# Cross-engine ordering of the PSUM reads in the per-tile projection loop that opens the second layer

A Trainium2 kernel in raw Bass, reviewed for correctness before it was run.

## The reference

~~~python
import numpy as np
import jax
import jax.numpy as jnp
def _softmax(x, axis=-1):
    return jax.nn.softmax(x, axis=axis)
def _gelu(x):
    return jax.nn.gelu(x, approximate=True)
def _silu(x):
    return jax.nn.silu(x)
def _sigmoid(x):
    return jax.nn.sigmoid(x)
def _layernorm(x, axis=-1, eps=1e-05):
    m = jnp.mean(x, axis=axis, keepdims=True)
    v = jnp.var(x, axis=axis, keepdims=True)
    return (x - m) / jnp.sqrt(v + eps)
def _scatter_add(tgt, idx, src, axis=0):
    return tgt.at[idx].add(src)
def _segment_sum(src, seg, n):
    return jax.ops.segment_sum(src, seg, n)
kernel_name = 'mk_adj_preln_d2_adj_r2_f0a128'
def setup_inputs(seed: int=0):
    np.random.seed(seed)
    _w = jnp.asarray
    def _rec_inputs():
        import jax
        import jax.numpy as jnp
        _gk = jax.random.key(seed)
        x = -0.0005207 + 1.001 * jax.random.normal(jax.random.fold_in(_gk, 1), (3327, 256), jnp.float32)
        _a = jax.random.bernoulli(jax.random.fold_in(_gk, 2), 0.00961827, (3327, 3327))
        _a = jnp.logical_or(_a, jnp.eye(3327, dtype=bool))
        _af = _a.astype(jnp.float32)
        _af = _af * jax.random.uniform(jax.random.fold_in(_gk, 3), (3327, 3327), jnp.float32, 0.05, 1)
        adj = _af
        return (x, adj)
    x, adj = _rec_inputs()
    def _L0_gnn_setup():
        import jax, jax.numpy as jnp
        import numpy as np
        N, D_IN, D_ATTN, STEPS, P_NUC, TAU = (2048, 256, 64, 2, 0.9, 1.0)
        LN_EPS = 1e-05
        def _xavier(key, shape):
            fan_in, fan_out = (shape[-2], shape[-1])
            lim = np.sqrt(6.0 / (fan_in + fan_out))
            return jax.random.uniform(key, shape, jnp.float32, -lim, lim)
        def _adj_from_feats(Xa, W1, W2, W3):
            Q = Xa @ W1
            K = Xa @ W3
            logits = Q @ W2 @ K.T / TAU
            idx = jnp.argsort(-logits, axis=1)
            vals = jnp.take_along_axis(logits, idx, axis=1)
            csum = jnp.cumsum(jax.nn.softmax(vals, axis=1), axis=1)
            k_i = jnp.sum(csum < P_NUC, axis=1) + 1
            ranks = jnp.arange(logits.shape[1])[None, :]
            keep_sorted = ranks < k_i[:, None]
            inv = jnp.argsort(idx, axis=1)
            keep = jnp.take_along_axis(keep_sorted, inv, axis=1)
            masked = jnp.where(keep, logits, -jnp.inf)
            return jax.nn.softmax(masked, axis=1)
        key = jax.random.key(seed)
        ks = jax.random.split(key, 9)
        return {'X': jax.random.normal(ks[0], (N, D_IN), jnp.float32), 'S': jax.random.uniform(ks[1], (N, N), jnp.float32), 'W1': _xavier(ks[2], (D_IN, D_ATTN)), 'W2': _xavier(ks[3], (D_ATTN, D_ATTN)), 'W3': _xavier(ks[4], (D_IN, D_ATTN)), 'U1': _xavier(ks[5], (STEPS, D_IN, D_IN)), 'U2': _xavier(ks[6], (STEPS, D_IN, D_IN)), 'U3': _xavier(ks[7], (STEPS, D_IN, D_IN)), 'gamma': jnp.ones((D_IN,), jnp.float32), 'beta': jnp.zeros((D_IN,), jnp.float32)}
    _L0_gnn_all = _L0_gnn_setup()
    _L0_gnn_in = {k: v for k, v in _L0_gnn_all.items() if k in ('W1', 'W2', 'W3', 'U1', 'U2', 'U3', 'gamma', 'beta')}
    del _L0_gnn_all
    def _L1_gnn_setup():
        import jax, jax.numpy as jnp
        import numpy as np
        N = 3072
        D_IN = 256
        D_OUT = 256
        DENSITY = 0.005
        key = jax.random.key(seed)
        ks = jax.random.split(key, 12)
        x = jax.random.normal(ks[0], (N, D_IN), dtype=jnp.float32)
        adj_a = (jax.random.uniform(ks[1], (N, N)) < DENSITY).astype(jnp.float32)
        adj_b = (jax.random.uniform(ks[2], (N, N)) < DENSITY).astype(jnp.float32)
        W_sa = jax.random.normal(ks[3], (D_IN, D_OUT), dtype=jnp.float32) * (1.414 / np.sqrt(D_IN + D_OUT))
        a_sa = jax.random.normal(ks[4], (1, 2 * D_OUT), dtype=jnp.float32) * (1.414 / np.sqrt(1 + 2 * D_OUT))
        stdv = 1.0 / np.sqrt(D_OUT)
        W_gcnb = jax.random.uniform(ks[5], (D_IN, D_OUT), minval=-stdv, maxval=stdv, dtype=jnp.float32)
        b_gcnb = jax.random.uniform(ks[6], (D_OUT,), minval=-stdv, maxval=stdv, dtype=jnp.float32)
        s = 1.0 / np.sqrt(2 * D_IN)
        Wa = jax.random.uniform(ks[7], (1, 2 * D_IN), minval=-s, maxval=s, dtype=jnp.float32)
        ba = jax.random.uniform(ks[8], (1,), minval=-s, maxval=s, dtype=jnp.float32)
        Wb = jax.random.uniform(ks[9], (1, 2 * D_IN), minval=-s, maxval=s, dtype=jnp.float32)
        bb = jax.random.uniform(ks[10], (1,), minval=-s, maxval=s, dtype=jnp.float32)
        return {'x': x, 'adj_a': adj_a, 'adj_b': adj_b, 'W_sa': W_sa, 'a_sa': a_sa, 'W_gcnb': W_gcnb, 'b_gcnb': b_gcnb, 'Wa': Wa, 'ba': ba, 'Wb': Wb, 'bb': bb}
    _L1_gnn_all = _L1_gnn_setup()
    _L1_gnn_in = {k: v for k, v in _L1_gnn_all.items() if k in ('W_sa', 'a_sa', 'W_gcnb', 'b_gcnb', 'Wa', 'ba', 'Wb', 'bb')}
    del _L1_gnn_all
    return {'x': x, 'adj': adj, 'L0_gnn_W1': _L0_gnn_in['W1'], 'L0_gnn_W2': _L0_gnn_in['W2'], 'L0_gnn_W3': _L0_gnn_in['W3'], 'L0_gnn_U1': _L0_gnn_in['U1'], 'L0_gnn_U2': _L0_gnn_in['U2'], 'L0_gnn_U3': _L0_gnn_in['U3'], 'L0_gnn_gamma': _L0_gnn_in['gamma'], 'L0_gnn_beta': _L0_gnn_in['beta'], 'L1_gnn_W_sa': _L1_gnn_in['W_sa'], 'L1_gnn_a_sa': _L1_gnn_in['a_sa'], 'L1_gnn_W_gcnb': _L1_gnn_in['W_gcnb'], 'L1_gnn_b_gcnb': _L1_gnn_in['b_gcnb'], 'L1_gnn_Wa': _L1_gnn_in['Wa'], 'L1_gnn_ba': _L1_gnn_in['ba'], 'L1_gnn_Wb': _L1_gnn_in['Wb'], 'L1_gnn_bb': _L1_gnn_in['bb']}
def reference(x, adj, L0_gnn_W1, L0_gnn_W2, L0_gnn_W3, L0_gnn_U1, L0_gnn_U2, L0_gnn_U3, L0_gnn_gamma, L0_gnn_beta, L1_gnn_W_sa, L1_gnn_a_sa, L1_gnn_W_gcnb, L1_gnn_b_gcnb, L1_gnn_Wa, L1_gnn_ba, L1_gnn_Wb, L1_gnn_bb):
    import jax
    import jax.numpy as jnp
    def _L0_gnn_ref(X, S, W1, W2, W3, U1, U2, U3, gamma, beta):
        import jax, jax.numpy as jnp
        import numpy as np
        N, D_IN, D_ATTN, STEPS, P_NUC, TAU = (2048, 256, 64, 2, 0.9, 1.0)
        LN_EPS = 1e-05
        def _xavier(key, shape):
            fan_in, fan_out = (shape[-2], shape[-1])
            lim = np.sqrt(6.0 / (fan_in + fan_out))
            return jax.random.uniform(key, shape, jnp.float32, -lim, lim)
        def _adj_from_feats(Xa, W1, W2, W3):
            Q = Xa @ W1
            K = Xa @ W3
            logits = Q @ W2 @ K.T / TAU
            idx = jnp.argsort(-logits, axis=1)
            vals = jnp.take_along_axis(logits, idx, axis=1)
            csum = jnp.cumsum(jax.nn.softmax(vals, axis=1), axis=1)
            k_i = jnp.sum(csum < P_NUC, axis=1) + 1
            ranks = jnp.arange(logits.shape[1])[None, :]
            keep_sorted = ranks < k_i[:, None]
            inv = jnp.argsort(idx, axis=1)
            keep = jnp.take_along_axis(keep_sorted, inv, axis=1)
            masked = jnp.where(keep, logits, -jnp.inf)
            return jax.nn.softmax(masked, axis=1)
        n = X.shape[0]
        S = S + jnp.eye(n, dtype=X.dtype)
        Rf = S / jnp.clip(S.sum(axis=1, keepdims=True), 1e-12)
        Rb = S / jnp.clip(S.sum(axis=0), 1e-12)[:, None]
        Xf, Xb, Xa = (X, X, X)
        Z = jnp.zeros_like(X)
        for s in range(STEPS):
            A = _adj_from_feats(Xa, W1, W2, W3)
            Xf = Rf @ Xf
            Xb = Rb @ Xb
            Xa = A @ Xa
            Z = Z + (Xf @ U1[s] + Xb @ U2[s] + Xa @ U3[s])
        Y = X + Z
        mu = Y.mean(axis=-1, keepdims=True)
        var = Y.var(axis=-1, keepdims=True)
        return (Y - mu) / jnp.sqrt(var + LN_EPS) * gamma + beta
    def _L1_gnn_ref(x, adj_a, adj_b, W_sa, a_sa, W_gcnb, b_gcnb, Wa, ba, Wb, bb):
        import jax, jax.numpy as jnp
        import numpy as np
        N = 3072
        D_IN = 256
        D_OUT = 256
        DENSITY = 0.005
        type_sum_a = adj_a @ x
        type_sum_b = adj_b @ x
        attn_a = jax.nn.sigmoid(jnp.concatenate([type_sum_a, x], axis=1) @ Wa.T + ba)
        attn_b = jax.nn.sigmoid(jnp.concatenate([type_sum_b, x], axis=1) @ Wb.T + bb)
        h = x @ W_sa
        Hd = h.shape[1]
        s_left = h @ a_sa[0, :Hd]
        s_right = h @ a_sa[0, Hd:]
        scores = s_left[:, None] + s_right[None, :]
        e = jnp.where(adj_a != 0, jnp.exp(-jax.nn.leaky_relu(scores, 0.01)), 0.0)
        attn = e / (jnp.sum(e, axis=1, keepdims=True) + 1e-05)
        x_a = attn @ h
        x_b = adj_b @ (x @ W_gcnb) + b_gcnb
        return jax.nn.sigmoid(attn_a * x_a + attn_b * x_b)
    h = jnp.maximum(_layernorm(x, axis=-1), 0.0)
    x = x + _L0_gnn_ref(h, adj, L0_gnn_W1, L0_gnn_W2, L0_gnn_W3, L0_gnn_U1, L0_gnn_U2, L0_gnn_U3, L0_gnn_gamma, L0_gnn_beta)
    h = jnp.maximum(_layernorm(x, axis=-1), 0.0)
    x = x + _L1_gnn_ref(h, adj, adj, L1_gnn_W_sa, L1_gnn_a_sa, L1_gnn_W_gcnb, L1_gnn_b_gcnb, L1_gnn_Wa, L1_gnn_ba, L1_gnn_Wb, L1_gnn_bb)
    return x
_drawn_inputs = setup_inputs
def setup_inputs(seed=0):
    import zlib
    import numpy as np
    out = dict(_drawn_inputs(seed))
    spreads = {'L0_gnn_gamma': (1.0, 0.2), 'L0_gnn_beta': (0.0, 0.1)}
    factors = {'L1_gnn_W_sa': 23.228, 'L1_gnn_a_sa': 54.537, 'L1_gnn_b_gcnb': 40.064, 'L1_gnn_Wa': 29.264}
    for name, (base, spread) in spreads.items():
        noise = np.random.default_rng([zlib.crc32(name.encode()), seed]).standard_normal(out[name].shape)
        drawn = base * np.exp(spread * noise) if base else spread * noise
        out[name] = jnp.asarray(drawn.astype(out[name].dtype))
    for name, factor in factors.items():
        out[name] = (out[name] * factor).astype(out[name].dtype)
    return out
~~~

## The kernel before

This version failed with a data race:

~~~text
PsumBankConflict: PSUM bank conflict (core 0): Activation READ(bank_s) and the earlier DVE READ(bank_s) both use PSUM bank 6, partitions 0-31, and nothing orders them: the earlier instruction is DVE instruction #4191 and engine Activation is only synchronized with DVE instructions through #4189. Two engines may not access one 2048-byte PSUM bank within the same 32-partition quadrant at the same time, reads included and whether or not their bytes overlap (here partitions 0-127 on DVE and 0-127 on Activation): the bank is one single-ported RAM per partition and the hardware does not arbitrate. On trn2 the NEFF runs to completion and NRT reports TRAINIUM_NC_ERROR_TYPE_PSUM_COLLISION (NRT_EXEC_COMPLETED_WITH_ERR, code 1004), a colliding read can return corrupted data and a colliding Activation or DVE write is mostly dropped; measured for every pairing of a PE write, an Activation read or write and a DVE read or write in one block, clean across quadrants and across banks. Order the two with a semaphore wait, or put them on different banks. (neuron-cc's scheduler fences such pairs, in a pass concourse does not run; Tile serializes the accesses to each PSUM bank.)
[cut]
~~~

~~~python
from contextlib import ExitStack
import numpy as np
import concourse.bass as bass
from concourse import mybir
F32 = mybir.dt.float32
U8 = mybir.dt.uint8
I32 = mybir.dt.int32
ALU = mybir.AluOpType
ACT = mybir.ActivationFunctionType
AX = mybir.AxisListType.X
P = 128
N = 3327
NT = -(-N // P)
NP = NT * P
D = 256
DA = 64
W = D + 2
HALF = NT // 2
LC = 512
NL = -(-N // LC)
AC = -(-NT // 4)
PAIRS = NT // 2
P_NUC = 0.9
LN_EPS = 1e-5
CLIP = 1e-12
FLOOR = (1.0 - P_NUC) * 0.999 / N
SPAN = 1.01 / FLOOR
FAST_STEPS = (8, 12)
EXACT_STEPS = 24
EXACT_ROUNDS = 4
SLACK = 4e-6
def chunk_base(step):
    return (NT, NT + 8 * NT, NT + 18 * NT)[step]
def build(nc, x, adj_t, adj_n, w1t, w2, w3, u_all, wh, wg, rows, gate_bias, out):
    V = nc.vector
    with ExitStack() as ctx:
        def sb(name, shape, dt=F32):
            return ctx.enter_context(nc.sbuf_tensor(name, shape, dt))
        def ps(name, shape):
            return ctx.enter_context(nc.psum_tensor(name, shape, F32))
        def sem(name):
            return ctx.enter_context(nc.semaphore(name))
        xs = sb("xs", [P, NT * W])
        fb = sb("fb", [P, NT * 2 * D])
        xa = sb("xa", [P, NT * W])
        kq = [sb(f"kq{s}", [P, NP]) for s in range(2)]
        e_buf = [sb(f"e{i}", [P, NP]) for i in range(2)]
        a_buf = sb("a_buf", [P, NP])
        ring = sb("ring", [P, 2, HALF * P])
        tr = [sb(f"tr{i}", [P, 4 * P]) for i in range(2)]
        junk = sb("junk", [P, NP], U8)
        stage = sb("stage", [P, 6 * D])
        ident = sb("ident", [P, P])
        ones = sb("ones", [P, P])
        diag = sb("diag", [P, P])
        wqk = sb("wqk", [P, 2 * P])
        w1t_sb = sb("w1t_sb", [DA, D])
        w2_sb = sb("w2_sb", [DA, DA])
        q_st = [sb(f"q_st{i}", [DA, P]) for i in range(2)]
        neg_max = [sb(f"neg_max{i}", [P, 1]) for i in range(2)]
        z = [sb(f"z{i}", [P, 1]) for i in range(2)]
        inv_kept = [sb(f"inv_kept{i}", [P, 1]) for i in range(2)]
        inv_sum = sb("inv_sum", [P, 2])
        inv_sums = sb("inv_sums", [P, 2 * NT])
        tgt = sb("tgt", [P, 2])
        lo = sb("lo", [P, 1])
        hi = sb("hi", [P, 1])
        mid = sb("mid", [P, 1])
        wid = sb("wid", [P, 1])
        inc = sb("inc", [P, 1])
        mass = sb("mass", [P, 1])
        above = sb("above", [P, 1])
        top8 = sb("top8", [P, 8])
        cum8 = sb("cum8", [P, 8])
        tau = sb("tau", [P, 1])
        kept = sb("kept", [P, 1])
        bad = sb("bad", [P, 2])
        flag = sb("flag", [P, 32])
        flag_t = sb("flag_t", [P, 32])
        flag_i = sb("flag_i", [P, 1], I32)
        bst = sb("bst", [P, 6])
        mv = sb("mv", [P, 2])
        mvs = sb("mvs", [P, 2 * NT])
        std = sb("std", [P, NT])
        rstd = sb("rstd", [P, NT])
        shift = sb("shift", [P, NT])
        n_sr = sb("n_sr", [P, NT])
        n_s = sb("n_s", [P, 2])
        hb = sb("hb", [P, 2 * NT])
        gate = sb("gate", [P, 4])
        den = sb("den", [P, 1])
        gb_sb = sb("gb_sb", [P, 2])
        x1 = fb[:, 0:NT * D]
        slb = fb[:, NT * D:NT * D + NP]
        hh = xa
        u_sb = kq[0][:, 0:6 * 2 * D]
        flat_ring = ring[:, :, :].rearrange("p a b -> p (a b)")
        wh_sb = flat_ring[:, 0:2 * W]
        wg_sb = flat_ring[:, 2 * W:4 * W]
        rows_sb = flat_ring[:, 4 * W:4 * W + 5 * D]
        gamma, beta, a_left, a_right, b_gcn = (rows_sb[:, i * D:(i + 1) * D] for i in range(5))
        ts_st = stage[:, 0:D]
        h_st = stage[:, D:2 * D]
        work = stage[:, 2 * D:3 * D]
        work2 = stage[:, 3 * D:4 * D]
        out_st = [stage[:, 4 * D:5 * D], stage[:, 5 * D:6 * D]]
        bank_l = [ps(f"bank_l{i}", [P, LC]) for i in range(3)]
        bank_t = [ps(f"bank_t{i}", [P, LC]) for i in range(2)]
        bank_xa = ps("bank_xa", [P, LC])
        bank_s = ps("bank_s", [P, LC])
        bank_m = ps("bank_m", [P, LC])
        x_in = sem("x_in")
        w_in = sem("w_in")
        wqk_in = sem("wqk_in")
        u_in = sem("u_in")
        late_in = sem("late_in")
        const_ready = sem("const_ready")
        stats_ready = sem("stats_ready")
        std_ready = sem("std_ready")
        rstd_ready = sem("rstd_ready")
        h_ready = sem("h_ready")
        w12_done = sem("w12_done")
        w12_ready = sem("w12_ready")
        tr_done = sem("tr_done")
        tr_ready = sem("tr_ready")
        tr_used = sem("tr_used")
        kq_ready = sem("kq_ready")
        q_in = [sem(f"q_in{i}") for i in range(2)]
        l_done = sem("l_done")
        l_copied = sem("l_copied")
        max_ready = sem("max_ready")
        exp_ready = sem("exp_ready")
        a_ready = sem("a_ready")
        xa_ready = sem("xa_ready")
        adj_in = [sem(f"adj_in{i}") for i in range(2)]
        adj_used = sem("adj_used")
        inv_ready = sem("inv_ready")
        s_ready = sem("s_ready")
        y_ready = sem("y_ready")
        hh_read = sem("hh_read")
        diag_ready = sem("diag_ready")
        sl_done = sem("sl_done")
        sl_ready = sem("sl_ready")
        hh_ready = sem("hh_ready")
        full_in = [sem(f"full_in{i}") for i in range(2)]
        score_ready = sem("score_ready")
        score_exp = sem("score_exp")
        et_ready = sem("et_ready")
        ts_done = sem("ts_done")
        ts_ready = sem("ts_ready")
        att_done = sem("att_done")
        gate_arg = sem("gate_arg")
        gate_exp = sem("gate_exp")
        comb_ready = sem("comb_ready")
        comb_exp = sem("comb_exp")
        out_ready = sem("out_ready")
        out_sent = [sem(f"out_sent{i}") for i in range(2)]
        block = ctx.enter_context(nc.Block())
        def steps(eng, iteration):
            iteration(0, 0, True, False)
            with eng.Fori(0, PAIRS - 1) as pr:
                iteration(2 * pr + 1, 1, True, True)
                iteration(2 * pr + 2, 0, True, True)
            iteration(NT - 1, 1, True, True)
            iteration(NT, 0, False, True)
        @block.sync
        def _(sp):
            sp.dma_start(x1, x).then_inc(x_in, 16)
            sp.dma_start(w1t_sb[:, :], w1t).then_inc(w_in, 16)
            sp.dma_start(w2_sb[:, :], w2).then_inc(w_in, 16)
            for c in range(2):
                sp.dma_start(wqk[:, c * P:c * P + DA], w3[c * P:(c + 1) * P, :]).then_inc(wqk_in, 16)
            def load_q(step, k, par):
                sp.dma_start(q_st[par][:, :], kq[step][DA:P, bass.ds(k * P, P)]).then_inc(q_in[par], 16)
            def load_adj(src, k, half, piece):
                sp.wait_ge(adj_used, piece + 1)
                sp.dma_start(ring[:, half, :], src[bass.ds(2 * k + half, 1), :, :].rearrange(
                    "a p n -> (a p) n")).then_inc(adj_in[half], 16)
            def pieces(step, k):
                if step == 0:
                    for j, src in enumerate((adj_t, adj_t, adj_n, adj_n)):
                        load_adj(src, k, j % 2, 4 * k + j)
                else:
                    for half in range(2):
                        load_adj(adj_t, k, half, 4 * NT + 2 * k + half)
            for step in range(2):
                sp.wait_ge(kq_ready, (step + 1) * NT)
                load_q(step, 0, 0)
                load_q(step, 1, 1)
                if step == 1:
                    sp.wait_ge(l_done, NL * NT)
                    sp.dma_start(u_sb, u_all).then_inc(u_in, 16)
                with sp.Fori(0, PAIRS - 1) as pr:
                    for u in range(2):
                        pieces(step, 2 * pr + u)
                        sp.wait_ge(l_done, NL * (step * NT + 2 * pr + u + 1))
                        load_q(step, 2 * pr + u + 2, u)
                for u in range(2):
                    pieces(step, NT - 2 + u)
            sp.wait_ge(adj_used, 6 * NT + 2)
            sp.wait_ge(y_ready, NT)
            sp.dma_start(wh_sb, wh).then_inc(late_in, 16)
            sp.dma_start(wg_sb, wg).then_inc(late_in, 16)
            sp.dma_start(rows_sb, rows).then_inc(late_in, 16)
            sp.dma_start(gb_sb[:, :], gate_bias).then_inc(late_in, 16)
            sp.dma_start(x1, x).then_inc(x_in, 16)
            def load_full(k, par):
                for half in range(2):
                    sp.dma_start(e_buf[par][:, half * HALF * P:(half + 1) * HALF * P],
                                 adj_t[bass.ds(2 * k + half, 1), :, :].rearrange("a p n -> (a p) n")
                                 ).then_inc(full_in[par], 16)
            def store(k, par):
                sp.wait_ge(out_ready, k + 1)
                sp.dma_start(out[bass.ds(k * P, P), :], out_st[par]).then_inc(out_sent[par], 16)
            sp.wait_ge(a_ready, 2 * NT)
            sp.wait_ge(tr_ready, chunk_base(2) + 2)
            load_full(0, 0)
            load_full(1, 1)
            with sp.Fori(0, PAIRS - 1) as pr:
                for u in range(2):
                    sp.wait_ge(et_ready, 2 * pr + u + 1)
                    sp.wait_ge(ts_done, 2 * pr + u + 1)
                    load_full(2 * pr + u + 2, u)
                    store(2 * pr + u, u)
            store(NT - 2, 0)
            sp.wait_ge(out_ready, NT)
            sp.dma_start(out[(NT - 1) * P:N, :], out_st[1][0:N - (NT - 1) * P, :]).then_inc(out_sent[1], 16)
            for u in range(2):
                sp.wait_ge(out_sent[u], 16 * PAIRS)
        @block.gpsimd
        def _(pool):
            nc.gpsimd.memset(ident[:, :], 0.0)
            nc.gpsimd.memset(ones[:, :], 1.0)
            nc.gpsimd.memset(flag[:, :], 0.0)
            for e in e_buf:
                nc.gpsimd.memset(e[:, N:NP], 0.0)
            for rows_with_ones in (xs, xa):
                cols = rows_with_ones[:, :].rearrange("p (k w) -> p k w", w=W)
                nc.gpsimd.memset(cols[:, :, D:W], 1.0)
            pool.drain()
            nc.gpsimd.affine_select(out=ident[:, :], in_=ident[:, :], compare_op=ALU.not_equal, fill=1.0,
                                    base=0, pattern=[[-1, P]], channel_multiplier=1)
            pool.drain().then_inc(const_ready, 1)
        @block.tensor
        def _(pe):
            mm = nc.tensor.matmul
            pe.sem_inc(adj_used, 2)
            pe.sem_inc(tr_used, 2)
            pe.sem_inc(att_done, 2)
            pe.wait_ge(const_ready, 1)
            pe.wait_ge(w_in, 32)
            for c in range(2):
                last = mm(bank_m[:, c * DA:(c + 1) * DA], w1t_sb[:, c * P:(c + 1) * P], w2_sb[:, :],
                          start=True, stop=True)
            last.then_inc(w12_done, 1)
            pe.wait_ge(w12_ready, 1)
            pe.wait_ge(wqk_in, 32)
            def transpose_chunk(g, par, blocks):
                pe.wait_ge(tr_ready, g + 1)
                for b, source in enumerate(blocks):
                    last = nc.tensor.transpose(bank_t[par][:, b * P:(b + 1) * P], source, ident[:, :])
                last.then_inc(tr_done, 1)
            def use_chunk(g, par, products):
                pe.wait_ge(tr_ready, g + 3)
                for o, b, other, start, stop in products:
                    last = mm(o, tr[par][:, b * P:(b + 1) * P], other, start=start, stop=stop)
                last.then_inc(tr_used, 1)
            def two_blocks(rows):
                return rows[:, 0:P], rows[:, P:2 * P]
            def project_kq(g, par, m):
                pe.wait_ge(tr_ready, g + 3)
                pe.wait_ge(kq_ready, m)
                for c in range(2):
                    last = mm(bank_m[:, 0:P], wqk[:, c * P:(c + 1) * P], tr[par][:, c * P:(c + 1) * P],
                              start=(c == 0), stop=(c == 1))
                last.then_inc(tr_used, 1)
            with pe.Fori(0, PAIRS) as pr:
                for u in range(2):
                    pe.wait_ge(h_ready, 2 * pr + u + 1)
                    transpose_chunk(2 * pr + u, u, two_blocks(stage[:, 5 * D:6 * D]))
                    project_kq(2 * pr + u, u, 2 * pr + u)
            def logits(step, k, par):
                n = step * NT + k
                pe.wait_ge(q_in[par], 16 * (step * PAIRS + k // 2 + 1))
                for c in range(NL):
                    width = min(LC, N - c * LC)
                    pe.wait_ge(l_copied, NL * n + c - 2 if c >= 3 else NL * n)
                    mm(bank_l[c % 3][:, 0:width], q_st[par][:, :], kq[step][0:DA, c * LC:c * LC + width],
                       start=True, stop=True).then_inc(l_done, 1)
            def s_product(step, k):
                pe.wait_ge(s_ready, step * NT + k)
                src, row, width = (xs, W, D + 1) if step == 0 else (fb, 2 * D, 2 * D)
                mm(bank_s[:, 0:width], ident[:, :], src[:, bass.ds(k * row, width)], start=True, stop=False)
                for half in range(2):
                    pe.wait_ge(adj_in[half], 16 * (2 * k + 1 if step == 0 else 2 * NT + k + 1))
                    for b in range(HALF):
                        j = half * HALF + b
                        last = mm(bank_s[:, 0:width], ring[:, half, b * P:(b + 1) * P],
                                  src[:, j * row:j * row + width], start=False, stop=(j == NT - 1))
                    last.then_inc(adj_used, 1)
                if step == 0:
                    mm(bank_s[:, D + 2:D + 3], ident[:, :], ones[:, 0:1], start=True, stop=False)
                    for half in range(2):
                        pe.wait_ge(adj_in[half], 16 * (2 * k + 2))
                        for b in range(HALF):
                            last = mm(bank_s[:, D + 2:D + 3], ring[:, half, b * P:(b + 1) * P], ones[:, 0:1],
                                      start=False, stop=(half == 1 and b == HALF - 1))
                        last.then_inc(adj_used, 1)
            def a_product(step, k):
                n = step * NT + k
                g = chunk_base(step) + (8 if step == 0 else 10) * k
                src = xs if step == 0 else xa
                pe.wait_ge(a_ready, n + 1)
                def product(c):
                    if c == 0:
                        pe.wait_ge(xa_ready, n)
                    use_chunk(g + c, c % 2, [(bank_xa[:, 0:D], j % 4, src[:, j * W:j * W + D],
                                              j == 0, j == NT - 1) for j in range(4 * c, min(4 * c + 4, NT))])
                for c in range(AC):
                    transpose_chunk(g + c, c % 2, [a_buf[:, j * P:(j + 1) * P]
                                                   for j in range(4 * c, min(4 * c + 4, NT))])
                    if c:
                        product(c - 1)
                product(AC - 1)
                if step == 0:
                    pe.wait_ge(xa_ready, n + 1)
                    transpose_chunk(g + 7, 1, two_blocks(stage[:, 5 * D:6 * D]))
                    project_kq(g + 7, 1, NT + k)
                    return
                def four_blocks(c):
                    return [stage[:, (4 * c + b) * P:(4 * c + b + 1) * P] for b in range(4)]
                def z_product(c):
                    use_chunk(g + 7 + c, (7 + c) % 2,
                              [(bank_m[:, 0:D], b, u_sb[:, (4 * c + b) * D:(4 * c + b + 1) * D],
                                c == 0 and b == 0, c == 2 and b == 3) for b in range(4)])
                pe.wait_ge(s_ready, n + 1)
                pe.wait_ge(u_in, 16)
                pe.wait_ge(kq_ready, 2 * NT)
                pe.wait_ge(y_ready, k)
                transpose_chunk(g + 7, 1, four_blocks(0))
                transpose_chunk(g + 8, 0, four_blocks(1))
                z_product(0)
                pe.wait_ge(xa_ready, n + 1)
                transpose_chunk(g + 9, 1, four_blocks(2))
                z_product(1)
                z_product(2)
            for step in range(2):
                def iteration(k, par, begins, ends):
                    if begins:
                        logits(step, k, par)
                        s_product(step, k)
                    if ends:
                        a_product(step, k - 1)
                steps(pe, iteration)
            pe.wait_ge(late_in, 64)
            with pe.Fori(0, PAIRS) as pr:
                for u in range(2):
                    k = 2 * pr + u
                    g = chunk_base(2) + k
                    pe.wait_ge(h_ready, NT + k + 1)
                    transpose_chunk(g, u, two_blocks(h_st))
                    pe.wait_ge(hh_ready, k)
                    pe.wait_ge(hh_read, k)
                    use_chunk(g, u, [(bank_s[:, 0:W], c, wh_sb[:, c * W:(c + 1) * W], c == 0, c == 1)
                                     for c in range(2)])
                    pe.wait_ge(diag_ready, k + 1)
                    pe.wait_ge(sl_ready, k)
                    mm(bank_m[:, 0:P], ones[:, :], diag[:, :], start=True, stop=True).then_inc(sl_done, 1)
            def layer(k, par):
                g = chunk_base(2) + NT + k
                pe.wait_ge(full_in[par], 32 * (k // 2 + 1))
                pe.wait_ge(ts_ready, k)
                for j in range(NT):
                    last = mm(bank_xa[:, 0:D], e_buf[par][:, j * P:(j + 1) * P], xs[:, j * W:j * W + D],
                              start=(j == 0), stop=(j == NT - 1))
                last.then_inc(ts_done, 1)
                pe.wait_ge(et_ready, k + 1)
                pe.wait_ge(comb_ready, k + 1)
                for j in range(NT):
                    last = mm(bank_l[par][:, 0:D + 1], kq[par][:, j * P:(j + 1) * P], hh[:, j * W:j * W + D + 1],
                              start=(j == 0), stop=(j == NT - 1))
                last.then_inc(att_done, 1)
                pe.wait_ge(ts_ready, k + 1)
                transpose_chunk(g, par, two_blocks(ts_st))
                pe.wait_ge(comb_ready, k + 2)
                use_chunk(g, par, [(bank_l[2][:, 0:W], c, wg_sb[:, c * W:(c + 1) * W], c == 0, c == 1)
                                   for c in range(2)])
            pe.wait_ge(hh_ready, NT)
            with pe.Fori(0, PAIRS) as pr:
                for u in range(2):
                    layer(2 * pr + u, u)
        @block.scalar
        def _(act):
            def copy(dst, src, scale=1.0):
                return nc.scalar.activation(dst, src, ACT.Copy, scale=scale)
            act.sem_inc(tr_ready, 2)
            def copy_chunk(g, par, width):
                act.wait_ge(tr_done, g + 1)
                act.wait_ge(tr_used, g + 1)
                copy(tr[par][:, 0:width], bank_t[par][:, 0:width]).then_inc(tr_ready, 1)
            def root(count):
                act.wait_ge(stats_ready, count)
                nc.scalar.activation(std[:, :], std[:, :], ACT.Sqrt).then_inc(std_ready, 1)
                act.wait_ge(rstd_ready, count)
            def norm_relu(dst, k):
                return nc.scalar.activation(dst, x1[:, bass.ds(k * D, D)], ACT.Relu,
                                            bias=shift[:, bass.ds(k, 1)], scale=rstd[:, bass.ds(k, 1)])
            act.wait_ge(w12_done, 1)
            for c in range(2):
                last = copy(wqk[:, c * P + DA:(c + 1) * P], bank_m[:, c * DA:(c + 1) * DA])
            last.then_inc(w12_ready, 1)
            root(1)
            with act.Fori(0, PAIRS) as pr:
                for u in range(2):
                    k = 2 * pr + u
                    norm_relu(stage[:, 5 * D:6 * D], k)
                    norm_relu(xs[:, bass.ds(k * W, D)], k).then_inc(h_ready, 1)
                    copy_chunk(k, u, 2 * P)
                    act.wait_ge(tr_used, k + 3)
                    copy(kq[0][:, bass.ds(k * P, P)], bank_m[:, 0:P]).then_inc(kq_ready, 1)
            def exps(step, k, par):
                n = step * NT + k
                for c in range(NL):
                    width = min(LC, N - c * LC)
                    act.wait_ge(l_done, NL * n + c + 1)
                    if c == 0:
                        act.wait_ge(a_ready, n - 1 if step or not isinstance(k, int) else max(n - 1, 0))
                    copy(e_buf[par][:, c * LC:c * LC + width], bank_l[c % 3][:, 0:width]).then_inc(l_copied, 1)
                act.wait_ge(max_ready, n + 1)
                nc.scalar.activation(e_buf[par][:, 0:N], e_buf[par][:, 0:N], ACT.Exp, bias=neg_max[par][:, :],
                                     accum_out=z[par][:, :]).then_inc(exp_ready, 1)
            def out_of_a(step, k, par):
                n = step * NT + k
                g = chunk_base(step) + (8 if step == 0 else 10) * k
                for c in range(AC):
                    copy_chunk(g + c, c % 2, P * min(4, NT - 4 * c))
                act.wait_ge(tr_used, g + AC + 2)
                copy(stage[:, 5 * D:6 * D], bank_xa[:, 0:D], inv_kept[par][:, :])
                if step == 0:
                    copy(xa[:, bass.ds(k * W, D)], bank_xa[:, 0:D], inv_kept[par][:, :]).then_inc(xa_ready, 1)
                    copy_chunk(g + 7, 1, 2 * P)
                    act.wait_ge(tr_used, g + 10)
                    copy(kq[1][:, bass.ds(k * P, P)], bank_m[:, 0:P]).then_inc(kq_ready, 1)
                else:
                    copy(stage[:, 4 * D:5 * D], xa[:, bass.ds(k * W, D)]).then_inc(xa_ready, 1)
                    copy_chunk(g + 7, 1, 4 * P)
                    copy_chunk(g + 8, 0, 4 * P)
                    copy_chunk(g + 9, 1, 4 * P)
            def out_of_s(step, k):
                act.wait_ge(inv_ready, step * NT + k + 1)
                act.wait_ge(adj_used, 4 * k + 6 if step == 0 else 4 * NT + 2 * k + 4)
                if step == 0:
                    copy(fb[:, bass.ds(k * 2 * D, D)], bank_s[:, 0:D], inv_sum[:, 0:1])
                    copy(fb[:, bass.ds(k * 2 * D + D, D)], bank_s[:, 0:D], inv_sum[:, 1:2]).then_inc(s_ready, 1)
                else:
                    copy(stage[:, 0:2 * D], fb[:, bass.ds(k * 2 * D, 2 * D)])
                    copy(stage[:, 2 * D:3 * D], bank_s[:, 0:D], inv_sum[:, 0:1])
                    copy(stage[:, 3 * D:4 * D], bank_s[:, D:2 * D], inv_sum[:, 1:2]).then_inc(s_ready, 1)
            for step in range(2):
                def iteration(k, par, begins, ends):
                    if begins:
                        exps(step, k, par)
                    if ends:
                        out_of_a(step, k - 1, 1 - par)
                    if begins:
                        out_of_s(step, k)
                steps(act, iteration)
            root(2)
            root(3)
            with act.Fori(0, PAIRS) as pr:
                for u in range(2):
                    k = 2 * pr + u
                    g = chunk_base(2) + k
                    norm_relu(h_st, k)
                    norm_relu(xs[:, bass.ds(k * W, D)], k).then_inc(h_ready, 1)
                    copy_chunk(g, u, 2 * P)
                    act.wait_ge(tr_used, g + 3)
                    copy(hh[:, bass.ds(k * W, D)], bank_s[:, 0:D]).then_inc(hh_ready, 1)
                    act.wait_ge(sl_done, k + 1)
                    copy(slb[:, bass.ds(k * P, P)], bank_m[:, 0:P]).then_inc(sl_ready, 1)
            def layer(k, par, begins, ends):
                if begins:
                    act.wait_ge(score_ready, k + 1)
                    nc.scalar.activation(a_buf[:, :], a_buf[:, :], ACT.Exp).then_inc(score_exp, 1)
                if ends:
                    g = chunk_base(2) + NT + k - 1
                    copy_chunk(g, 1 - par, 2 * P)
                    act.wait_ge(gate_arg, k)
                    nc.scalar.activation(gate[:, 2:4], gate[:, 0:2], ACT.Exp, scale=-1.0).then_inc(gate_exp, 1)
                    act.wait_ge(comb_ready, k + 2)
                    nc.scalar.activation(work2, work2, ACT.Exp, scale=-1.0).then_inc(comb_exp, 1)
                if begins:
                    act.wait_ge(ts_done, k + 1)
                    copy(ts_st, bank_xa[:, 0:D]).then_inc(ts_ready, 1)
            steps(act, layer)
        @block.vector
        def _(dve):
            dve.sem_inc(comb_ready, 2)
            dve.wait_ge(const_ready, 1)
            def tile_stats(src, k):
                V.bn_stats(bst[:, :], src)
                dve.drain()
                V.bn_aggr(mv[:, :], bst[:, :])
                dve.drain()
                V.tensor_copy(mvs[:, bass.ds(2 * k, 2)], mv[:, :])
            def norms(count):
                both = mvs[:, :].rearrange("p (k t) -> p k t", t=2)
                dve.drain()
                V.tensor_scalar(std[:, :], both[:, :, 1], LN_EPS, None, ALU.add).then_inc(stats_ready, 1)
                dve.wait_ge(std_ready, count)
                V.reciprocal(rstd[:, :], std[:, :])
                dve.drain()
                V.scalar_tensor_tensor(out=shift[:, :], in0=both[:, :, 0], scalar=-1.0, in1=rstd[:, :],
                                       op0=ALU.mult, op1=ALU.mult).then_inc(rstd_ready, 1)
            dve.wait_ge(x_in, 16)
            with dve.Fori(0, NT) as k:
                tile_stats(x1[:, bass.ds(k * D, D)], k)
            norms(1)
            def mass_above(e, bound):
                V.scalar_tensor_tensor(out=junk[:, 0:N], in0=e[:, 0:N], scalar=bound, in1=e[:, 0:N],
                                       op0=ALU.is_ge, op1=ALU.mult, accum_out=mass[:, :])
                dve.drain()
            def search(par, halvings):
                e = e_buf[par]
                ratio = [SPAN ** (0.5 ** (i + 1)) for i in range(halvings)]
                V.tensor_scalar(tgt[:, 0:1], z[par][:, :], P_NUC, None, ALU.mult)
                V.tensor_scalar(tgt[:, 1:2], z[par][:, :], P_NUC, 1.0 - SLACK, ALU.mult, ALU.mult)
                V.tensor_scalar(lo[:, :], z[par][:, :], FLOOR, None, ALU.mult)
                V.tensor_scalar(mid[:, :], z[par][:, :], FLOOR, ratio[0], ALU.mult, ALU.mult)
                dve.drain()
                for i in range(halvings):
                    mass_above(e, mid[:, :])
                    V.tensor_scalar(inc[:, :], mass[:, :], tgt[:, 0:1], ratio[i] - 1.0, ALU.is_ge, ALU.mult)
                    dve.drain()
                    V.scalar_tensor_tensor(out=lo[:, :], in0=inc[:, :], scalar=1.0, in1=lo[:, :],
                                           op0=ALU.add, op1=ALU.mult)
                    dve.drain()
                    if i + 1 < halvings:
                        V.tensor_scalar(mid[:, :], lo[:, :], ratio[i + 1], None, ALU.mult)
                    else:
                        V.tensor_scalar(hi[:, :], lo[:, :], ratio[i] * (1.0 + 1e-6), None, ALU.mult)
                    dve.drain()
            def threshold(par):
                e = e_buf[par]
                V.scalar_tensor_tensor(out=a_buf[:, :], in0=e[:, :], scalar=hi[:, :], in1=e[:, :],
                                       op0=ALU.is_lt, op1=ALU.mult, accum_out=mass[:, :])
                dve.drain()
                V.max(top8[:, :], a_buf[:, :])
                V.tensor_scalar(above[:, :], mass[:, :], -1.0, z[par][:, :], ALU.mult, ALU.add)
                dve.drain()
                V.tensor_tensor_scan(cum8[:, :], top8[:, :], top8[:, :], above[:, :], ALU.add, ALU.max)
                dve.drain()
                V.tensor_tensor(cum8[:, :], cum8[:, :], top8[:, :], ALU.subtract)
                dve.drain()
                V.tensor_scalar(cum8[:, :], cum8[:, :], tgt[:, 0:1], 4.0, ALU.is_ge, ALU.mult)
                dve.drain()
                V.tensor_tensor(cum8[:, :], cum8[:, :], top8[:, :], ALU.add)
                dve.drain()
                V.tensor_reduce(tau[:, :], cum8[:, :], AX, ALU.min)
                dve.drain()
                V.scalar_tensor_tensor(out=a_buf[:, :], in0=e[:, :], scalar=tau[:, :], in1=e[:, :],
                                       op0=ALU.is_ge, op1=ALU.mult, accum_out=kept[:, :])
                dve.drain()
            def search_exactly(par):
                e = e_buf[par]
                first = SPAN ** (0.5 ** FAST_STEPS[0]) - 1.0
                V.tensor_scalar(wid[:, :], lo[:, :], first * 1.01, None, ALU.mult)
                dve.drain()
                with dve.Fori(0, EXACT_STEPS):
                    V.tensor_scalar(wid[:, :], wid[:, :], 0.5, None, ALU.mult)
                    dve.drain()
                    V.tensor_tensor(mid[:, :], lo[:, :], wid[:, :], ALU.add)
                    dve.drain()
                    mass_above(e, mid[:, :])
                    V.scalar_tensor_tensor(out=inc[:, :], in0=mass[:, :], scalar=tgt[:, 0:1], in1=wid[:, :],
                                           op0=ALU.is_ge, op1=ALU.mult)
                    dve.drain()
                    V.tensor_tensor(lo[:, :], lo[:, :], inc[:, :], ALU.add)
                    dve.drain()
                V.scalar_tensor_tensor(out=hi[:, :], in0=lo[:, :], scalar=1.0 + 2.0 ** -22, in1=wid[:, :],
                                       op0=ALU.mult, op1=ALU.add)
                dve.drain()
                with dve.Fori(0, EXACT_ROUNDS):
                    threshold(par)
                    V.tensor_scalar(bad[:, 0:1], kept[:, :], tgt[:, 1:2], None, ALU.is_lt)
                    V.tensor_tensor(inc[:, :], tau[:, :], hi[:, :], ALU.subtract)
                    dve.drain()
                    V.scalar_tensor_tensor(out=hi[:, :], in0=inc[:, :], scalar=bad[:, 0:1], in1=hi[:, :],
                                           op0=ALU.mult, op1=ALU.add)
                    dve.drain()
            def drop_ties(par):
                tie = e_buf[par]
                V.tensor_scalar(tie[:, :], a_buf[:, :], tau[:, :], None, ALU.is_equal)
                V.reciprocal(inc[:, :], tau[:, :])
                V.tensor_tensor(mid[:, :], tgt[:, 0:1], kept[:, :], ALU.subtract)
                dve.drain()
                V.tensor_tensor_scan(tie[:, :], tie[:, :], tie[:, :], 0.0, ALU.add, ALU.max)
                V.scalar_tensor_tensor(out=mid[:, :], in0=mid[:, :], scalar=inc[:, :], in1=ones[:, 0:1],
                                       op0=ALU.mult, op1=ALU.add)
                dve.drain()
                V.tensor_tensor(mid[:, :], mid[:, :], tie[:, NP - 1:NP], ALU.add)
                dve.drain()
                V.scalar_tensor_tensor(out=tie[:, :], in0=tie[:, :], scalar=mid[:, :], in1=a_buf[:, :],
                                       op0=ALU.is_ge, op1=ALU.mult)
                dve.drain()
                V.tensor_scalar(tie[:, :], tie[:, :], tau[:, :], tau[:, :], ALU.is_equal, ALU.mult)
                dve.drain()
                V.scalar_tensor_tensor(out=a_buf[:, :], in0=tie[:, :], scalar=-1.0, in1=a_buf[:, :],
                                       op0=ALU.mult, op1=ALU.add, accum_out=kept[:, :])
                dve.drain()
            def mask(step, k, par):
                g = chunk_base(step) + (8 if step == 0 else 10) * k
                dve.wait_ge(tr_done, g - (1 if step == 0 else 3))
                threshold(par)
                V.tensor_scalar(bad[:, 0:1], kept[:, :], tgt[:, 1:2], 100.0, ALU.is_lt, ALU.mult)
                V.tensor_scalar(bad[:, 1:2], kept[:, :], tau[:, :], tgt[:, 0:1], ALU.subtract, ALU.is_ge)
                dve.drain()
                V.tensor_tensor(flag[:, 0:1], bad[:, 0:1], bad[:, 1:2], ALU.add)
                dve.drain()
                V.transpose(flag_t[:, :], flag[:, :])
                dve.drain()
                V.tensor_reduce(flag_i[:, :], flag_t[:, :], AX, ALU.max)
                dve.drain()
                worst = [V.value_load(flag_i[32 * q:32 * q + 1, 0:1]) for q in range(4)]
                worst = worst[0] + worst[1] + worst[2] + worst[3]
                with dve.If(worst > 0):
                    with dve.If(worst > 99):
                        search_exactly(par)
                    drop_ties(par)
                V.reciprocal(inv_kept[par][:, :], kept[:, :]).then_inc(a_ready, 1)
            def inverse_sums(step, k):
                dve.wait_ge(s_ready, step * NT + k)
                if step == 0:
                    dve.wait_ge(adj_used, 4 * k + 6)
                    V.tensor_scalar(inv_sum[:, :], bank_s[:, D:D + 4:2], CLIP, None, ALU.max)
                    dve.drain()
                    V.reciprocal(inv_sum[:, :], inv_sum[:, :]).then_inc(inv_ready, 1)
                    dve.drain()
                    V.tensor_copy(inv_sums[:, bass.ds(2 * k, 2)], inv_sum[:, :])
                else:
                    V.tensor_copy(inv_sum[:, :], inv_sums[:, bass.ds(2 * k, 2)]).then_inc(inv_ready, 1)
            for step in range(2):
                def iteration(k, par, begins, ends):
                    n = step * NT + k
                    if begins:
                        dve.wait_ge(l_copied, NL * n + NL)
                        V.tensor_reduce(neg_max[par][:, :], e_buf[par][:, 0:N], AX, ALU.max,
                                        negate=True).then_inc(max_ready, 1)
                    if ends:
                        mask(step, k - 1, 1 - par)
                    if begins:
                        inverse_sums(step, k)
                        dve.wait_ge(exp_ready, n + 1)
                        search(par, FAST_STEPS[step])
                    if ends and step == 1:
                        dve.wait_ge(tr_used, chunk_base(1) + 10 * (k - 1) + 12)
                        y = xs[:, bass.ds((k - 1) * W, D)]
                        V.tensor_tensor(y, bank_m[:, 0:D], y, ALU.add).then_inc(y_ready, 1)
                steps(dve, iteration)
            dve.drain()
            with dve.Fori(0, NT) as k:
                tile_stats(xs[:, bass.ds(k * W, D)], k)
            norms(2)
            dve.wait_ge(x_in, 32)
            dve.wait_ge(late_in, 64)
            dve.drain()
            with dve.Fori(0, NT) as k:
                x1_k = x1[:, bass.ds(k * D, D)]
                V.tensor_scalar(work, xs[:, bass.ds(k * W, D)], rstd[:, bass.ds(k, 1)], shift[:, bass.ds(k, 1)],
                                ALU.mult, ALU.add)
                dve.drain()
                V.tensor_tensor(work, work, gamma, ALU.mult)
                dve.drain()
                V.tensor_tensor(work, work, beta, ALU.add)
                dve.drain()
                V.tensor_tensor(x1_k, x1_k, work, ALU.add)
                dve.drain()
                tile_stats(x1_k, k)
            norms(3)
            with dve.Fori(0, NT) as k:
                dve.wait_ge(tr_used, chunk_base(2) + k + 3)
                for i, (a, w) in enumerate(((a_left, work), (a_right, work2))):
                    V.scalar_tensor_tensor(out=w, in0=bank_s[:, 0:D], scalar=-1.0, in1=a, op0=ALU.mult,
                                           op1=ALU.mult, accum_out=n_s[:, i:i + 1])
                V.tensor_copy(hb[:, bass.ds(2 * k, 2)], bank_s[:, D:W]).then_inc(hh_read, 1)
                dve.drain()
                dve.wait_ge(sl_done, k)
                V.tensor_scalar(diag[:, :], ident[:, :], n_s[:, 0:1], None, ALU.mult).then_inc(diag_ready, 1)
                V.tensor_copy(n_sr[:, bass.ds(k, 1)], n_s[:, 1:2])
            def scores(k):
                grid = a_buf[:, :].rearrange("p (j c) -> p j c", c=P)
                V.tensor_tensor(grid, slb[:, bass.ds(k * P, P)].unsqueeze(1).to_broadcast([P, NT, P]),
                                n_sr[:, :].unsqueeze(2).to_broadcast([P, NT, P]), ALU.add)
                dve.drain()
                V.scalar_tensor_tensor(out=a_buf[:, :], in0=a_buf[:, :], scalar=0.01, in1=a_buf[:, :],
                                       op0=ALU.mult, op1=ALU.min).then_inc(score_ready, 1)
            def masked(k, par):
                dve.wait_ge(score_exp, k + 1)
                dve.wait_ge(full_in[par], 32 * (k // 2 + 1))
                dve.wait_ge(att_done, k + 1)
                V.scalar_tensor_tensor(out=kq[par][:, :], in0=e_buf[par][:, :], scalar=0.0, in1=a_buf[:, :],
                                       op0=ALU.not_equal, op1=ALU.mult).then_inc(et_ready, 1)
            def combine(k, par):
                att, gcn = bank_l[par], bank_l[2]
                dve.wait_ge(att_done, k + 3)
                dve.wait_ge(tr_used, chunk_base(2) + NT + k + 3)
                V.tensor_tensor(gate[:, 0:2], gcn[:, D:W], hb[:, bass.ds(2 * k, 2)], ALU.add)
                V.tensor_scalar(den[:, :], att[:, D:D + 1], 1e-5, None, ALU.add)
                dve.drain()
                V.tensor_tensor(gate[:, 0:2], gate[:, 0:2], gb_sb[:, :], ALU.add).then_inc(gate_arg, 1)
                V.tensor_tensor(work, gcn[:, 0:D], b_gcn, ALU.add)
                V.reciprocal(den[:, :], den[:, :])
                dve.wait_ge(gate_exp, k + 1)
                V.tensor_scalar(gate[:, 2:4], gate[:, 2:4], 1.0, None, ALU.add)
                dve.drain()
                V.reciprocal(gate[:, 2:4], gate[:, 2:4])
                dve.drain()
                V.tensor_tensor(den[:, :], den[:, :], gate[:, 2:3], ALU.mult)
                V.tensor_scalar(work, work, gate[:, 3:4], None, ALU.mult)
                dve.drain()
                V.scalar_tensor_tensor(out=work2, in0=att[:, 0:D], scalar=den[:, :], in1=work, op0=ALU.mult,
                                       op1=ALU.add).then_inc(comb_ready, 1)
                dve.wait_ge(comb_exp, k + 1)
                V.tensor_scalar(work2, work2, 1.0, None, ALU.add)
                dve.drain()
                V.reciprocal(work2, work2)
                dve.drain()
                dve.wait_ge(out_sent[par], 16 * (k // 2))
                V.tensor_tensor(out_st[par], work2, x1[:, bass.ds(k * D, D)], ALU.add).then_inc(out_ready, 1)
            def layer(k, par, begins, ends):
                if begins:
                    scores(k)
                if ends:
                    combine(k - 1, 1 - par)
                if begins:
                    masked(k, par)
            dve.wait_ge(sl_ready, NT)
            dve.drain()
            steps(dve, layer)
INPUTS = ("x", "adj_t", "adj_n", "w1t", "w2", "w3", "u_all", "wh", "wg", "rows", "gate_bias")
def kernel(**inputs):
    import concourse.bacc as bacc
    from concourse.bass_utils import run_bass_kernel_spmd
    a = {k: np.asarray(v) for k, v in inputs.items()}
    f32 = np.float32
    x = np.zeros((NP, D), f32)
    x[:N] = a["x"]
    adj = np.zeros((NP, NP), f32)
    adj[:N, :N] = a["adj"]
    blocks = adj.reshape(NT, P, NT, P)
    def halves(b):
        return np.ascontiguousarray(b.reshape(NT, P, 2, HALF * P).transpose(0, 2, 1, 3)).reshape(
            2 * NT, P, HALF * P)
    def by_feature(w):
        return np.ascontiguousarray(w.reshape(2, P, -1).transpose(1, 0, 2)).reshape(P, -1)
    u = [a["L0_gnn_U1"][0], a["L0_gnn_U2"][0], a["L0_gnn_U1"][1], a["L0_gnn_U2"][1],
         a["L0_gnn_U3"][0], a["L0_gnn_U3"][1]]
    wa, wb = a["L1_gnn_Wa"][0], a["L1_gnn_Wb"][0]
    rows = np.concatenate([a["L0_gnn_gamma"], a["L0_gnn_beta"], a["L1_gnn_a_sa"][0], a["L1_gnn_b_gcnb"]])
    gate_bias = np.concatenate([a["L1_gnn_ba"], a["L1_gnn_bb"]])
    arrays = {
        "x": np.ascontiguousarray(x.reshape(NT, P, D).transpose(1, 0, 2)).reshape(P, NT * D),
        "adj_t": halves(blocks.transpose(0, 3, 2, 1)),
        "adj_n": halves(blocks.transpose(2, 1, 0, 3)),
        "w1t": np.ascontiguousarray(a["L0_gnn_W1"].T),
        "w2": a["L0_gnn_W2"],
        "w3": a["L0_gnn_W3"],
        "u_all": np.concatenate([by_feature(w) for w in u], axis=1),
        "wh": by_feature(np.concatenate([a["L1_gnn_W_sa"], wa[D:, None], wb[D:, None]], axis=1)),
        "wg": by_feature(np.concatenate([a["L1_gnn_W_gcnb"], wa[:D, None], wb[:D, None]], axis=1)),
        "rows": np.ascontiguousarray(np.broadcast_to(rows, (P, rows.size))),
        "gate_bias": np.ascontiguousarray(np.broadcast_to(gate_bias, (P, 2))),
    }
    nc = bacc.Bacc("TRN2", target_bir_lowering=False, num_devices=1)
    args, fed = [], {}
    for name in INPUTS:
        fed[f"in_{name}"] = np.ascontiguousarray(arrays[name])
        args.append(nc.dram_tensor(f"in_{name}", arrays[name].shape, F32, kind="ExternalInput").ap())
    out = nc.dram_tensor("out", (N, D), F32, kind="ExternalOutput").ap()
    build(nc, *args, out)
    r = run_bass_kernel_spmd(nc, [fed], core_ids=[0])
    return r.results[0]["out"]
~~~

## The change

The second layer projects each normalised tile into `bank_s`. The Activation engine copies out `hh`, and the Vector engine forms the two attention dot products and the gate terms from the same bank. The change makes the Vector engine start its reads only after Activation's copy for that tile has completed, so the two engines take turns on the bank. Handing the bank back to the Tensor engine still goes through `hh_ready` and `hh_read`.

~~~diff
--- before.py
+++ after.py
@@ -677,9 +677,9 @@
                 dve.drain()
                 tile_stats(x1_k, k)
             norms(3)
             with dve.Fori(0, NT) as k:
-                dve.wait_ge(tr_used, chunk_base(2) + k + 3)
+                dve.wait_ge(hh_ready, k + 1)
                 for i, (a, w) in enumerate(((a_left, work), (a_right, work2))):
                     V.scalar_tensor_tensor(out=w, in0=bank_s[:, 0:D], scalar=-1.0, in1=a, op0=ALU.mult,
                                            op1=ALU.mult, accum_out=n_s[:, i:i + 1])
                 V.tensor_copy(hb[:, bass.ds(2 * k, 2)], bank_s[:, D:W]).then_inc(hh_read, 1)
~~~

## The check

The check is the build for the chip, then a run in the instruction-level simulator with its race detector on. The run must end, and the outputs must be finite and agree with the reference within bounds. The ways it can end:

A. it passes
B. a data race: two accesses to the same memory (SBUF, PSUM or DRAM) that nothing orders, a PSUM bank conflict among them
C. a semaphore race: a wait that different increments can meet, or an increment or clear that is not ordered with a wait and can change what the wait sees
D. deadlock or hang: instructions wait on each other for ever, whether the build finds the cycle, the simulator stops, or the run times out
E. NaN or inf turns up in an output or on the way
F. wrong values: finite, but they differ from the reference by more than the check allows
G. a read of memory that was never written or still holds another tile's data, or an access out of bounds
H. the build refuses the kernel: no space, an operand or instruction that the hardware rules do not allow, or a check of the builder such as low-precision accumulation
I. the chip stops the program with an error

## The review, before the run

**Reported conflict.** Before the change, ACT and DVE both left the same wait, `tr_used` at `chunk_base(2) + k + 3`, and read `bank_s` unordered. The message fits trip 0. ACT's latest knowledge of DVE there is `rstd_ready` from `norms(3)`, just ahead of the first `bank_s` reads. The PSUM page of the Trainium skill counts two reads of one bank and quadrant by different engines as a collision, so the pair needs a real edge.

**New order on `bank_s`, trip k.**
- PE writes, then `tr_used` reaches g+3.
- ACT waits for that and runs `copy(hh[...], bank_s[:, 0:D]).then_inc(hh_ready, 1)`.
- DVE now waits on `hh_ready` at k+1, so PE's write reaches it through ACT.
- DVE makes three reads; the last increments `hh_read`, and DVE completes in order.
- PE's next write waits on `hh_ready` and `hh_read` at the new k, so both readers have finished.
- ACT's read on trip k+1 follows PE's write, which followed `hh_read`, so the reverse pair is closed through PE.
- At trip 0, the earlier step-0 DVE reads precede `inv_ready`, and the step-1 ACT reads precede `hh_ready` in ACT's own program order.

**Deadlock in this loop.** ACT raises `hh_ready` to k+1 before it waits on `sl_done` at k+1. DVE needs only `hh_ready` k+1 and `sl_done` k before raising `diag_ready` k+1. PE then needs `diag_ready` k+1 and `sl_ready` k. No cycle exists. `hh_ready` ends at 26, has ACT as its only incrementer, and DVE's last wait is 26.

**What the removed wait also covered.** `diag` is still guarded by `dve.wait_ge(sl_done, k)`. `work` and `work2` are stage columns 2D to 4D; PE transposes only `h_st`, D to 2D, in this loop. `n_s` is read after a drain.

**Phase never reached before: `layer`.**
- `bank_l[par]`: PE waits `comb_ready` k+1. With the initial 2, this means combine(k-2) is done.
- `bank_l[2]`: PE waits `comb_ready` k+2, so combine(k-1) is done. DVE is the only reader of these banks here.
- `bank_xa`: only ACT reads it; PE waits `ts_ready` k.
- `bank_t`: chunk base 520 is even, so parity holds; `tr_ready` g+1 and `tr_used` g+1 order reuse.
- `bank_m`: the last DVE read, for `y`, precedes `diag_ready` 1.
- `kq[par]`: masked(k) waits `att_done` k+1, so layer k-2 has been read.
- `e_buf`: reload k+2 waits `et_ready` k+1 and `ts_done` k+1. Two DMAs add 32, and the consumers wait 32·(k//2+1).
- `a_buf`: `score_ready` and `score_exp` alternate DVE and ACT.
- `out_st`: combine(k) waits 16·(k//2) on `out_sent`; the final counts are 208 each.
- `gate` and `work2`: `gate_arg`/`gate_exp` and `comb_ready`/`comb_exp` alternate correctly.

**Progress in `layer`.** PE's `use_chunk` for k needs ACT's `copy_chunk` in trip k+1. That follows the exp on `score_ready` k+2, and DVE issues those scores after masked(k). combine(k) then gets `tr_used` 520+k+3. The sync engine issues load(k+2) before store(k), so no cycle appears.

**Shapes and layout.** 258 fp32 columns fit one bank, and eight PSUM tensors use eight banks. The last store is 127 rows. `adj_t` puts the neighbour on the partition and the target in the column, which suits both products. The slices of `fb` and `ring` fit.

**Numerics, least trusted.** The gate uses exp(-arg) without a clamp, and `Wa` is scaled by 29. An argument below about -88 gives inf, then 1/inf = 0, which is the right sigmoid. That matters only if infinities are refused on the way. The final sigmoid has the same form with values of perhaps 70 to 80. The attention logits use min(t, 0.01t), which stays in range by estimate. The nucleus cut is discontinuous, but it has tie and retry paths. Values in this phase were not reached by the failed run.

Chances: A 73%, B 7%, C 2%, D 2%, E 6%, F 8%, G 1%, H 0.5%, I 0.5%.

Forecast: A

## The result

The version failed with a data race.

~~~text
RaceCondition: Single-core race (core 0)
WRITE(n_s) without proper synchronization with prior op READ(n_s) which is DVE instruction #4194, but this WRITE is only synchronized with DVE instructions through #4193.
Prior Instruction I-4940 : DVE TensorCopy out=[dt.float32@n_sr_set:R[DVE_tmp_4943][[26, 128], [1, 1]]] in=[dt.float32@n_s_set+1:[[2, 128], [1, 1]]] 
Current Instruction I-4929 : DVE TensorScalarPtr out=[dt.float32@stage_set+768:[[1536, 128], [1, 256]], dt.float32@n_s_set+1:[[2, 128], [1, 1]]] in=[dt.float32@bank_s_set:[[512, 128], [1, 256]], -1, dt.float32@ring_set+1800:[[3328, 128], [1, 256]]] op0=AluOpType.mult reverse0=False op1=AluOpType.mult reverse1=False apply_transpose=False is_tensor_scalar_addr=False is_scalar_tensor_tensor=True is_tensor_tensor_scan=False negate_second_output=False 
  Fi
~~~

## The repair

A later version passed the same check. Against the failing version:

~~~diff
--- before.py
+++ after.py
@@ -23,6 +23,7 @@
 P_NUC = 0.9
 LN_EPS = 1e-5
 CLIP = 1e-12
+SIG_MIN = -87.0
 FLOOR = (1.0 - P_NUC) * 0.999 / N
 SPAN = 1.01 / FLOOR
 FAST_STEPS = (8, 12)
@@ -678,6 +679,7 @@
                 tile_stats(x1_k, k)
             norms(3)
             with dve.Fori(0, NT) as k:
+                dve.drain()
                 dve.wait_ge(hh_ready, k + 1)
                 for i, (a, w) in enumerate(((a_left, work), (a_right, work2))):
                     V.scalar_tensor_tensor(out=w, in0=bank_s[:, 0:D], scalar=-1.0, in1=a, op0=ALU.mult,
@@ -707,9 +709,11 @@
                 V.tensor_tensor(gate[:, 0:2], gcn[:, D:W], hb[:, bass.ds(2 * k, 2)], ALU.add)
                 V.tensor_scalar(den[:, :], att[:, D:D + 1], 1e-5, None, ALU.add)
                 dve.drain()
-                V.tensor_tensor(gate[:, 0:2], gate[:, 0:2], gb_sb[:, :], ALU.add).then_inc(gate_arg, 1)
+                V.tensor_tensor(gate[:, 0:2], gate[:, 0:2], gb_sb[:, :], ALU.add)
                 V.tensor_tensor(work, gcn[:, 0:D], b_gcn, ALU.add)
                 V.reciprocal(den[:, :], den[:, :])
+                dve.drain()
+                V.tensor_scalar(gate[:, 0:2], gate[:, 0:2], SIG_MIN, None, ALU.max).then_inc(gate_arg, 1)
                 dve.wait_ge(gate_exp, k + 1)
                 V.tensor_scalar(gate[:, 2:4], gate[:, 2:4], 1.0, None, ALU.add)
                 dve.drain()
@@ -719,7 +723,9 @@
                 V.tensor_scalar(work, work, gate[:, 3:4], None, ALU.mult)
                 dve.drain()
                 V.scalar_tensor_tensor(out=work2, in0=att[:, 0:D], scalar=den[:, :], in1=work, op0=ALU.mult,
-                                       op1=ALU.add).then_inc(comb_ready, 1)
+                                       op1=ALU.add)
+                dve.drain()
+                V.tensor_scalar(work2, work2, SIG_MIN, None, ALU.max).then_inc(comb_ready, 1)
                 dve.wait_ge(comb_exp, k + 1)
                 V.tensor_scalar(work2, work2, 1.0, None, ALU.add)
                 dve.drain()
@@ -728,6 +734,7 @@
                 dve.wait_ge(out_sent[par], 16 * (k // 2))
                 V.tensor_tensor(out_st[par], work2, x1[:, bass.ds(k * D, D)], ALU.add).then_inc(out_ready, 1)
             def layer(k, par, begins, ends):
+                dve.drain()
                 if begins:
                     scores(k)
                 if ends:
~~~

## Which parts matter

Each of these was run through the same check:

- the repair without its part at lines 722 to 722 (from `op1=ALU.add).then_inc(comb_ready, 1)`) of the failing version: passed the check
- only the part of the repair at lines 681 to 681 (from `dve.wait_ge(hh_ready, k + 1)`) of the failing version: failed with a data race ("RaceCondition: Single-core race (core 0) / WRITE(a_buf) without proper synchronization with prior op READ(a_buf) which is DVE instruction #4322, but this WRITE is only synchronized with DVE instructions through #4321. / Prior Instruction I-4956 : DVE TensorScalarPtr wait:S[att_done]>=1 out=[dt.float32@kq0_set:[[3328, 128], [1, 3328]]] in=[dt.float32@e0_set:[[3328, 128], [1, 3328]], 0, dt.float32@a_buf_set:[[3328, 128], [1, 3328]]] op0=AluOpType.not_equal reverse0=False op1=AluOpType.mult reverse1=False apply_transpose=False is_tensor_scalar_addr=False is")
- the repair without its part at lines 710 to 713 (from `V.tensor_tensor(gate[:, 0:2], gate[:, 0:2], gb_sb[:, :], ALU.add).then`) of the failing version: produced NaN or inf ("NonfiniteError: dt.float32@gate_set:[[4, 128], [1, 2]]_acted has 19 nonfinite elements, 7.421875%")
- the repair without its part at lines 731 to 731 (from `if begins:`) of the failing version: failed with a data race ("RaceCondition: Single-core race (core 0) / WRITE(a_buf) without proper synchronization with prior op READ(a_buf) which is DVE instruction #4322, but this WRITE is only synchronized with DVE instructions through #4321. / Prior Instruction I-4956 : DVE TensorScalarPtr wait:S[att_done]>=1 out=[dt.float32@kq0_set:[[3328, 128], [1, 3328]]] in=[dt.float32@e0_set:[[3328, 128], [1, 3328]], 0, dt.float32@a_buf_set:[[3328, 128], [1, 3328]]] op0=AluOpType.not_equal reverse0=False op1=AluOpType.mult reverse1=False apply_transpose=False is_tensor_scalar_addr=False is")
- only the part of the repair at lines 26 to 26 (from `FLOOR = (1.0 - P_NUC) * 0.999 / N`) of the failing version: failed with a data race, as before
- only the part of the repair at lines 731 to 731 (from `if begins:`) of the failing version: failed with a data race, as before

## Why

**The fault.** The race lies in `n_s[:, 1:2]`, between the end of one trip of the `NT` loop after `norms(3)` and the start of the next. The last instruction of a trip is `V.tensor_copy(n_sr[:, bass.ds(k, 1)], n_s[:, 1:2])`. It carries no semaphore increment and no drain follows it. The next trip waits on `hh_ready` and issues the two `scalar_tensor_tensor` instructions. The one with `i` = 1 writes `work2` and `n_s[:, 1:2]` through `accum_out`. The tool names this pair: a TensorCopy reading `n_s_set+1`, and a TensorScalarPtr writing `stage_set+768` (column 3·D, which is `work2`) and `n_s_set+1`.

**Why the wait gives no edge.** `hh_ready` does carry knowledge of DVE, but one instruction too little.

- DVE raises `diag_ready` on the `tensor_scalar` that writes `diag`.
- PE waits for it, multiplies, and in its next trip runs `use_chunk`, which raises `tr_used`.
- ACT waits on `tr_used`, copies `hh` and raises `hh_ready`.
- DVE therefore returns ordered after its `diag` instruction, and the `n_sr` copy comes straight after that one.

This matches "synchronized with DVE instructions through #4193" against #4194. The earlier report had ACT synchronised through #4189, which in trip 0 is the shift instruction of `norms(3)`. Counting on gives 4190 and 4191 for the two dot products, 4192 for `hb`, 4193 for `diag` and 4194 for `n_sr`. If the numbering is the same in both versions, the read belongs to trip 0 and the write to trip 1.

**Not caused by the change.** The old wait on `tr_used` reached DVE through the same PE chain, so it ended at `diag` too. The earlier version stopped on the bank conflict first. The message for this version no longer names that conflict.

**What the repair does.**

- `dve.drain()` at the top of this loop removes the printed message. With that line alone, the check goes on to a race on `a_buf`. The drain is a real order, because the copy must finish before the next trip's writes are issued. It does not merely silence the check.
- `dve.drain()` at the top of DVE's `layer` removes that second race. `masked(0)` reads `a_buf`, and `scores(1)` writes it knowing DVE only as far as the second instruction of `scores(0)`, through `score_ready` and `score_exp`. The repair without this line fails on exactly that.
- The clamp of `gate` to `SIG_MIN` cures a third fault, unrelated to the races. Without it the run ends with 19 nonfinite elements of the 256 in a `gate` view. The code explains this: `exp` of the negated argument overflows fp32 below about -88.7. The constant at line 26 only serves the clamps. Added alone, it left the race as before.
- The clamp of `work2` with its drain is not needed for this check: the repair without it passed.

**Left open.** No run took the loop's drain out of the full repair. The failing version and the runs of single other parts cover that case. A drain placed directly after the `n_sr` copy should serve as well (not run).

## On a chip

For the `n_s` pair harm looks unlikely, though no measurement shown covers this case: an earlier read against a later write on one engine. The Trainium skill's page on VectorE's perf modes measures stale same-engine reads after writes and says that one intervening DVE instruction removes them. Here the first dot product and a wait that goes round through PE and ACT stand between the read and the write, so by the code mainly the checker objects.

## The review in hindsight

The review missed the fault at "`n_s` is read after a drain." That closes only the write-then-read order inside a trip. It assumed that the next trip's write to the same columns was ordered after the last read, and no line was quoted for that. The review itself noted that PE waits on `diag_ready`. Asking which DVE instruction raises that semaphore would have shown that the `n_sr` copy stands behind it with neither increment nor drain.

The same step failed at "`a_buf`: `score_ready` and `score_exp` alternate DVE and ACT." That left out DVE's own last reader, `masked`, which is followed directly by the next `scores`. Elsewhere the code drains between almost all dependent DVE instructions. `tile_stats` has at least one drain between the last read of `mv` and its next write, so the two bare loop ends stood out.

The `bank_s` ordering was worked out correctly: the conflict did not come back. On the gate, the review saw the infinity and said it matters only if infinities are refused on the way. The partial run without the clamp shows that they are. That fault came behind the races, so it did not decide this letter.

## What to carry to other kernels

In a hand-synchronised loop, pair the last reads of a trip with the first writes of the next one, on the same engine too. A wait that comes back through other engines orders an engine's compute only up to the compute instruction that carried the increment; on the Vector, Activation or GpSimd engine, a compute instruction issued after it needs an increment, on itself or on a later compute instruction of the same engine, that is waited on, or a drain. When a change clears the first reported race, expect the code behind it to be unchecked: here two further races and a nonfinite value came to light in turn.
